# A change to a kernel

A Trainium2 kernel in Tile. Each change is traced through the code before it is run; then its result is given, and at the end why.

## The inputs

From the reference program:

~~~python
kernel_name = 'mk_recurrent_d1_jaxref_r4_78e0d2'
~~~

The reference program's inputs, by name, type and shape:

~~~text
L0_attn_x: float32 [8, 512, 512]
L0_attn_Wq: float32 [512, 512]
L0_attn_Wk: float32 [512, 512]
L0_attn_Wv: float32 [512, 512]
L0_attn_Wo: float32 [512, 512]
L0_attn_Wg1: float32 [512, 32]
L0_attn_Wg2: float32 [32, 512]
L0_attn_norm_weight: float32 [512]
L0_ffn_gate_w: float32 [16, 512]
L0_ffn_Wg: float32 [16, 512, 128]
L0_ffn_Wu: float32 [16, 512, 128]
L0_ffn_Wd: float32 [16, 128, 512]
L0_ffn_sWg: float32 [512, 128]
L0_ffn_sWu: float32 [512, 128]
L0_ffn_sWd: float32 [128, 512]
L0_ffn_shared_gate_w: float32 [512, 1]
~~~

## The kernel

This version passes the check below. Parts that the changes do not touch are left out, as marked.

~~~python
from contextlib import ExitStack, contextmanager, nullcontext
import numpy as np
import concourse.bass as bass
import concourse.tile as tile
from concourse import mybir
from concourse._compat import with_exitstack
from concourse.ap import dram_disjoint_views
F32 = mybir.dt.float32
F16 = mybir.dt.float16
I32 = mybir.dt.int32
U32 = mybir.dt.uint32
U16 = mybir.dt.uint16
AF = mybir.ActivationFunctionType
ALU = mybir.AluOpType
AX = mybir.AxisListType
P = 128
B, N, D = 8, 512, 512
H, HD = 16, 32
G, HG = 4, 4
C = 128
NC = N // C
NT = B * NC
KC = D // P
E, F, TOPK = 16, 128, 4
EA = E + 1
RK = HD
Q = 32
LN_EPS, RMS_EPS = 1e-5, 1e-6
BASE = 10000.0
NB = (B * N * TOPK + E * (P - 1)) // P
WE = KC * 2 * F + D
TMP = 4
FIRST = 2
NBQ = -(-NB // 4)
SURE = B * N * TOPK // P + E // 2
QUAD = 4
LATE = 4
GROUP = 16
SWAP = [(i + HD // 2) % HD for i in range(HD)]
def shape_constants():
# ... lines 41 to 52 left out
    c["carry"] = np.tile(c["lamc"][:, :, None, None] * (np.arange(NC - 1) > 0), (1, 1, HD, 1))
# ... lines 54 to 56 left out
    c["cos"] = np.tile(np.cos(ang), (2 * HG, 1))
    c["sin"] = np.tile(np.concatenate([-np.sin(ang), np.sin(ang)], axis=0), (HG, 1))
# ... lines 59 to 67 left out
    c["iota_e"] = np.tile(np.arange(E), (P, 1))
    c["reset"] = np.tile((np.arange(NT) > 0)[None], (P, E)).reshape(P, E * NT)
# ... lines 70 to 76 left out
def tile_block(ctx: ExitStack, tc: tile.TileContext, a: dict, out: bass.AP):
    nc = tc.nc
    PSUM = bass.MemoryType.PSUM
    x = a["x"]
    dram = ctx.enter_context(tc.tile_pool(name="dram", bufs=1, space=bass.MemoryType.DRAM))
    const = ctx.enter_context(tc.tile_pool(name="const", bufs=1))
    pp = ctx.enter_context(tc.tile_pool(name="pp", bufs=1, space=PSUM))
    def bank(tag, name):
        return pp.tile([P, 512], F32, tag=tag, name=name, bufs={"a": 4, "k": 1, "m": 1, "d": 2}[tag])
    xn_d = dram.tile([B * N, 2 * (D + E)], U16, name="xn_d", tag="xn_d")
    xT_d = [dram.tile([P, KC * N], F32, name=f"xT_d{b}", tag=f"xT_d{b}") for b in range(B)]
    sh_d = [dram.tile([N, D], F32, name=f"sh_d{b}", tag=f"sh_d{b}") for b in range(B)]
    s_d = [dram.tile([N, D], F32, name=f"s_d{b}", tag=f"s_d{b}") for b in range(FIRST)]
    y_d = dram.tile([NB * P, D], F32, name="y_d", tag="y_d")
    at_d = dram.tile([P, TOPK * NT], I32, name="at_d", tag="at_d")
    sg_d = dram.tile([P, NT], F32, name="sg_d", tag="sg_d")
    def load(pool, name, shape, dt=F32):
        t = pool.tile(shape, dt, tag=name, name=name, bufs=1)
        flat = t if len(shape) == 2 else t.rearrange(
            "p a b -> p (a b)" if len(shape) == 3 else "p a b c -> p (a b c)")
        nc.sync.dma_start(flat, a[name])
        return t
    def load_w(pool, name):
        t = pool.tile([P, KC, D], F32, tag=name, name=name, bufs=1)
        nc.sync.dma_start(t, a[name].rearrange("(k p) n -> p k n", p=P))
        return t
    root = const.tile([P, 1], F32, tag="root", name="root")
    nc.vector.memset(root, -0.5)
    eps_rms = const.tile([P, 1], F32, tag="eps_rms", name="eps_rms")
# ... lines 106 to 110 left out
    att = ctx.enter_context(tc.tile_pool(name="att", bufs=1, side="left"))
    scr1 = left.enter_context(tc.tile_pool(name="scr1", bufs=1, side="left"))
    p1 = right.enter_context(tc.tile_pool(name="p1", bufs=1, side="right"))
    xs_of = {}
    def load_x(b):
        t = p1.tile([P, NC, D], F32, tag="x", name=f"x_{b}", bufs=3)
        rows = x[b].rearrange("(t p) d -> p t d", p=P)
        for ts in [slice(i, i + 1) for i in range(NC)] if b == 0 else [slice(0, NC)]:
            nc.sync.dma_start(t[:, ts, :], rows[:, ts, :])
        xs_of[b] = t
# ... lines 121 to 124 left out
    sw = p1.tile([P, WE], F32, tag="sw", name="sw", bufs=1)
# ... lines 126 to 131 left out
    ones = p1.tile([P, P], F32, tag="ones", name="ones")
# ... lines 133 to 149 left out
    w4 = p1.tile([P, NT, TOPK], F32, tag="w4", name="w4")
    sgs = p1.tile([P, NT], F32, tag="sgs", name="sgs")
    posi = p1.tile([P, TOPK, NT], I32, tag="posi", name="posi")
    sp = const.tile([P, 2, TOPK * NT], F16, tag="slot", name="sp")
    eoff = const.tile([P, 2, NBQ], I32, tag="eoff", name="eoff")
    filled = const.tile([P, 1], I32, tag="filled", name="filled")
    def of_block(what, i):
        return eoff[i // NBQ * Q : i // NBQ * Q + 1, what, i % NBQ : i % NBQ + 1]
    idx = p1.tile([P, TOPK, NT], F32, tag="idx", name="idx")
    last_pe = []
    @contextmanager
    def on_pe():
        with tc.issue_after(last_pe[-1]) if last_pe else nullcontext():
            yield
        traced = nc.cur_bb.bb.instructions
        last_pe.append(next(
            i for i in reversed(traced) if i.engine == mybir.EngineType.PE))
    def behind(engine):
        last = next(
            (i for i in reversed(nc.cur_bb.bb.instructions) if i.engine == engine), None)
        return tc.issue_after(last) if last else nullcontext()
    POOL, DVE, ACT = (
        mybir.EngineType.Pool, mybir.EngineType.DVE, mybir.EngineType.Activation)
    xT_of, xT1_of, plT_of, lg_of, h1_of = ({} for _ in range(5))
    oh = p1.tile([P, TOPK, E, NT], F32, tag="oh", name="oh")
    mask = p1.tile([P, E, NT], F32, tag="mask", name="mask")
    def norm(b):
        xs = xs_of[b]
        mv = p1.tile([P, NC, 2], F32, tag="mv", name=f"mv_{b}", bufs=2)
        rstd = p1.tile([P, NC], F32, tag="rstd", name=f"rstd_{b}", bufs=2)
        tiles = [slice(t, t + 1) for t in range(NC)] if b == 0 else [slice(0, NC)]
        def center(ts):
            for t in range(ts.start, ts.stop):
                with behind(DVE):
                    nc.vector.tensor_scalar(
                        xs[:, t, :], xs[:, t, :], mv[:, t, 0:1], rstd[:, t : t + 1],
                        ALU.subtract, ALU.mult)
        for i, ts in enumerate(tiles):
            for t in range(ts.start, ts.stop):
                st = p1.tile([P, 6], F32, tag="st", name=f"st_{b}_{t}", bufs=4)
# ... lines 190 to 205 left out
    def halves(b):
        xs = xs_of[b]
        for t in range(NC):
            hs = p1.tile([P, D], U16, tag="hs", name=f"hs_{b}_{t}", bufs=4)
            with behind(POOL):
                nc.gpsimd.tensor_copy(
                    hs.rearrange("p (h d) -> p h d", h=2),
                    xs[:, t, D // 2 :].bitcast(U16).rearrange("p (d h) -> p h d", h=2))
            g = b * NC + t
            nc.sync.dma_start(xn_d[g * P : (g + 1) * P, D : 2 * D], hs)
    def turn(b):
        xs = xs_of[b]
        if b:
            xT = p1.tile([P, KC, N], F32, tag="xT1", name=f"xT1_{b}", bufs=2)
        else:
            xT = xT_of[b] = att.tile([P, KC, N], F32, tag="xT", name=f"xT_{b}", bufs=1)
# ... lines 222 to 235 left out
    def route_1(b):
        plT = bank("a", f"plT_{b}")
        with on_pe():
            for k in range(KC):
                for t in range(NC):
                    nc.tensor.matmul(
                        plT[t * Q : (t + 1) * Q, :P], lhsT=rt_w[:, k, :],
                        rhs=xT1_of[b][:, k, t * P : (t + 1) * P],
                        start=(k == 0), stop=(k == KC - 1))
        lT = p1.tile([P, P], F32, tag="lT", name=f"lT_{b}", bufs=1)
        nc.scalar.copy(lT, plT[:, :P])
        plT_of[b] = lT
    def route_2(b):
        lT = plT_of.pop(b)
        pl = bank("a", f"pl_{b}")
        with on_pe():
            nc.tensor.transpose(pl[:, :P], lT, ident)
        lg = p1.tile([P, NC, EA], F32, tag="lg", name=f"lg_{b}", bufs=2)
        nc.vector.tensor_copy(lg, pl[:, :P].rearrange("p (t q) -> p t q", q=Q)[:, :, :EA])
        nc.scalar.copy(
            sgs[:, b * NC : (b + 1) * NC],
            pl[:, :P].rearrange("p (t q) -> p t q", q=Q)[:, :, E])
        lg_of[b] = lg
    def route_3(b):
        lg = lg_of.pop(b)
        mx = p1.tile([P, NC, 8], F32, tag="mx", name=f"mx_{b}", bufs=2)
        ix = p1.tile([P, NC, 8], U32, tag="ix", name=f"ix_{b}", bufs=2)
# ... lines 263 to 266 left out
        nc.vector.tensor_copy(
            idx[:, :, bt].rearrange("p r t -> p t r"), ix[:, :, :TOPK])
        nc.vector.tensor_tensor(
            w4[:, bt, :], mx[:, :, :TOPK], mx[:, :, 0:1].to_broadcast([P, NC, TOPK]),
            ALU.subtract)
        for q in range(TOPK):
            nc.vector.tensor_tensor(
                oh[:, q, :, bt], idx[:, q, bt].unsqueeze(1).to_broadcast([P, E, NC]),
                iota_e.unsqueeze(2).to_broadcast([P, E, NC]), ALU.is_equal)
        for q in range(1, TOPK):
            nc.vector.tensor_tensor(
                mask[:, :, bt], mask[:, :, bt] if q > 1 else oh[:, 0, :, bt], oh[:, q, :, bt],
                ALU.add)
    def share_1(b):
        pg = bank("m", f"pg_{b}")
        pu = bank("d", f"pu_{b}")
        for ps, o in ((pg, 0), (pu, F)):
            with on_pe():
# ... lines 285 to 288 left out
        sl = p1.tile([P, N], F32, tag="sl", name=f"sl_{b}", bufs=2)
        nc.scalar.activation(sl, pg, AF.Silu)
        h = p1.tile([P, N], F32, tag="h1", name=f"h1_{b}", bufs=2)
        nc.vector.tensor_tensor(h, sl, pu, ALU.mult)
        h1_of[b] = h
    def share_2(b):
        h = h1_of.pop(b)
        xT1_of.pop(b)
        for t in range(NC):
            sh = p1.tile([P, D], F32, tag="sh1", name=f"sh1_{b}_{t}", bufs=6)
            py = bank("dama"[t], f"pys_{b}_{t}")
            with on_pe():
                nc.tensor.matmul(
                    py, lhsT=h[:, t * P : (t + 1) * P], rhs=sw[:, KC * 2 * F :],
                    start=True, stop=True)
            nc.scalar.copy(sh, py)
            nc.sync.dma_start(sh_d[b][t * P : (t + 1) * P, :], sh)
    def sort():
        nc.scalar.activation(w4, w4, AF.Exp)
        den = p1.tile([P, NT], F32, tag="den", name="den")
        nc.vector.tensor_reduce(den, w4, axis=AX.X, op=ALU.add)
        nc.vector.reciprocal(den, den)
        nc.vector.tensor_tensor(
            w4, w4, den.unsqueeze(2).to_broadcast([P, NT, TOPK]), ALU.mult)
        nc.scalar.activation(sgs, sgs, AF.Sigmoid)
        nc.sync.dma_start(sg_d, sgs)
        wt = p1.tile([P, NT, E], F32, tag="h1", name="wt", bufs=2)
        wr = p1.tile([P, NT, E], F32, tag="sl", name="wr", bufs=2)
        for r in range(TOPK):
            nc.gpsimd.tensor_tensor(
                wr if r else wt, oh[:, r].rearrange("p e t -> p t e"),
                w4[:, :, r : r + 1].to_broadcast([P, NT, E]), ALU.mult)
            if r:
                nc.gpsimd.tensor_tensor(wt, wt, wr, ALU.add)
        nc.sync.dma_start(
            xn_d[:, 2 * D :].rearrange("(t p) e -> p t e", p=P),
            wt.bitcast(U16))
        mf = mask.rearrange("p e t -> p (e t)")
        total = p1.tile([P, E * NT], F32, tag="lT", name="total", bufs=1)
        at = p1.tile([P, E, NT], F32, tag="at", name="at")
        af = at.rearrange("p e t -> p (e t)")
        for to, by, name in ((total, ones, "total"), (af, tri, "before")):
            ps = bank("a", f"p{name}")
            with on_pe():
                nc.tensor.matmul(ps, lhsT=by, rhs=mf, start=True, stop=True)
            nc.scalar.copy(to, ps)
        yield
        incl = p1.tile([P, E, NT], F32, tag="incl", name="incl")
        fl = incl.rearrange("p e t -> p (e t)")
        with behind(DVE):
            nc.vector.tensor_tensor_scan(fl, reset, total, 0.0, ALU.mult, ALU.add)
        ci = p1.tile([P, E], I32, tag="ci", name="ci")
        with behind(DVE):
            nc.vector.tensor_scalar(ci, incl[:, :, NT - 1], float(P - 1), None, ALU.add)
        with behind(DVE):
            nc.vector.tensor_scalar(ci, ci, 7, None, ALU.logical_shift_right)
        nb = p1.tile([P, E], F32, tag="nb", name="nb")
        with behind(DVE):
            nc.vector.tensor_copy(nb, ci)
        end = p1.tile([P, E], F32, tag="end", name="end")
        with behind(DVE):
            nc.vector.tensor_tensor_scan(end, ones[:, :E], nb, 0.0, ALU.mult, ALU.add)
        with behind(DVE):
            nc.vector.tensor_copy(filled, end[:, E - 1 : E])
        with behind(DVE):
            nc.vector.tensor_tensor(nb, end, nb, ALU.subtract)
        with behind(DVE):
            nc.vector.tensor_scalar(nb, nb, float(P), None, ALU.mult)
        yield
        with behind(DVE):
            nc.vector.tensor_tensor(fl, fl, total, ALU.subtract)
        with behind(DVE):
            nc.vector.tensor_tensor(af, af, fl, ALU.add)
        with behind(DVE):
            nc.vector.tensor_tensor(at, at, nb.unsqueeze(2).to_broadcast([P, E, NT]), ALU.add)
        yield
        oa = p1.tile([P, TOPK, E, NT], F32, tag="x", name="oa", bufs=3)
        pos = p1.tile([P, TOPK, NT], F32, tag="pos", name="pos")
        bl = p1.tile([P, 2, TOPK, NT], I32, tag="bl", name="bl")
        for r in range(TOPK):
            nc.gpsimd.tensor_tensor(oa[:, r], oh[:, r], at, ALU.mult)
            with behind(DVE):
                nc.vector.tensor_reduce(
                    pos[:, r], oa[:, r].rearrange("p e t -> p t e"), axis=AX.X, op=ALU.add)
            with behind(DVE):
                nc.vector.tensor_copy(posi[:, r], pos[:, r])
            with behind(DVE):
                nc.vector.tensor_scalar(bl[:, 0, r], posi[:, r], P - 1, None, ALU.bitwise_and)
            with behind(DVE):
                nc.vector.tensor_scalar(bl[:, 1, r], posi[:, r], 7, None, ALU.logical_shift_right)
            with behind(DVE):
                nc.vector.tensor_copy(
                    sp.rearrange("p w (r t) -> p w r t", t=NT)[:, :, r], bl[:, :, r])
            yield
        nc.sync.dma_start(at_d, posi.rearrange("p r t -> p (r t)"))
        cm = p1.tile([P, NBQ, E], F32, tag="xT1", name="cm", bufs=2)
        with behind(DVE):
            nc.vector.tensor_tensor(
                cm, end.unsqueeze(1).to_broadcast([P, NBQ, E]),
                iota_b.unsqueeze(2).to_broadcast([P, NBQ, E]), ALU.is_le)
        ef = p1.tile([P, NBQ], F32, tag="ef", name="ef")
        with behind(DVE):
            nc.vector.tensor_reduce(ef, cm, axis=AX.X, op=ALU.add)
        with behind(DVE):
            nc.vector.tensor_scalar(eoff[:, 0], ef, float(E - 1), float(WE), ALU.min, ALU.mult)
        with behind(DVE):
            nc.vector.tensor_scalar(eoff[:, 1], ef, float(E - 1), float(D), ALU.min, ALU.add)
        yield
    def table(room):
# ... lines 398 to 400 left out
        def part(*shape):
            n = int(np.prod(shape))
            free[0] += n
            flat = half[:, free[0] - n : free[0]]
            return flat.rearrange("p (q j) -> p q j", j=QUAD) if len(shape) == 2 else (
                flat.rearrange("p (u q j) -> p u q j", u=quads, j=QUAD))
        homes = [(part(quads, P, QUAD), part(quads, NB, QUAD))]
# ... lines 408 to 413 left out
        acc = room[:, free[0] // 2 :][:, :NB]
        nc.gpsimd.iota(
            count, [[1, NB], [0, QUAD]], base=0, channel_multiplier=0,
            allow_small_or_imprecise_dtypes=True)
        def rows(of, n):
            return of.rearrange("p (u j) -> p u j", j=QUAD).unsqueeze(2).to_broadcast(
                [P, of.shape[-1] // QUAD, n, QUAD])
        def make(i):
            place, block = homes[i // GROUP % 2]
            for u in range(0, quads, 2):
                us = slice(u, u + 2)
                lists = slice(i + u * QUAD, i + (u + 2) * QUAD)
                def counts(n):
                    return count[:, :n].unsqueeze(1).to_broadcast([P, 2, n, QUAD])
                nc.vector.tensor_tensor(
                    place[:, us], counts(P), rows(sp[:, 0, lists], P), ALU.is_equal)
                if u == 0:
                    nc.vector.tensor_tensor(
                        place[:, us], place[:, us], rows(half_token[:, lists.start % NT :][
                            :, : 2 * QUAD], P), ALU.mult)
                nc.vector.tensor_tensor(
                    block[:, us], counts(NB), rows(sp[:, 1, lists], NB), ALU.is_equal)
        def number(i, some):
            place = homes[i // GROUP % 2][0]
            for j in range(max(some[0], GROUP // 2), some[1]):
                row = place[:, j // QUAD, :, j % QUAD]
                t = (i + j) % NT
                nc.scalar.activation(row, row, AF.Copy, scale=token[:, t : t + 1])
# ... lines 442 to 472 left out
        t = const.tile([P, NB], I32, tag="slot", name="slot")
# ... lines 474 to 476 left out
    def home(b):
        return other[0] if other and (b - FIRST) % 2 else att
    def load_xT(b):
        xT = home(b).tile([P, KC, N], F32, tag="xT", name=f"xT_{b}", bufs=1)
        nc.sync.dma_start(xT.rearrange("p k n -> p (k n)"), xT_d[b])
        xT_of[b] = xT
    slots = []
    scr = [scr1]
    v_of, on_of, kT_of, qT_of, qd_of, sc_of, st_of, g1_of, rs_of, kd_of = ({} for _ in range(10))
    between = [lambda: None]
    kept, carry, blocked = [], [], []
    def value(b, t):
        if t == 0:
            v_of[b] = att.tile([P, NC, D], F32, tag="v", name=f"v_{b}", bufs=2)
        pv = bank("d" if t % 2 else "m", f"pv_{b}_{t}")
        for k in range(KC):
            with on_pe():
                nc.tensor.matmul(
                    pv, lhsT=xT_of[b][:, k, t * P : (t + 1) * P], rhs=wv[:, k, :],
                    start=(k == 0), stop=(k == KC - 1))
            between[0]()
        nc.scalar.copy(v_of[b][:, t, :], pv)
    def gate_1(b):
        pg1 = bank("a", f"pg1_{b}")
        with on_pe():
            for k in range(KC):
                for t in range(NC):
                    nc.tensor.matmul(
                        pg1[t * Q : (t + 1) * Q, :P], lhsT=wg1[:, k, :],
                        rhs=xT_of[b][:, k, t * P : (t + 1) * P],
                        start=(k == 0), stop=(k == KC - 1))
        g1_of[b] = att.tile([P, P], F32, tag="tmp", name=f"g1_{b}", bufs=TMP)
        nc.scalar.copy(g1_of[b], pg1[:, :P])
    def gate_2(b, tiles=range(NC)):
        if 0 in tiles:
            on_of[b] = home(b).tile([P, G, N], F32, tag="on", name=f"on_{b}", bufs=1)
        g1 = g1_of[b]
        p2s = {t: bank("a", f"p2_{b}_{t}") for t in tiles}
        with on_pe():
            for g in range(G):
                for t in tiles:
                    tq = slice(t * Q, (t + 1) * Q)
                    nc.tensor.matmul(
                        p2s[t][:, g * P : (g + 1) * P], lhsT=wg2[tq, g * P : (g + 1) * P],
                        rhs=g1[tq, :], start=True, stop=True)
        for t in tiles:
            nc.scalar.activation(
                on_of[b][:, :, t * P : (t + 1) * P],
                p2s[t].rearrange("p (g n) -> p g n", n=P), AF.Sigmoid)
        if NC - 1 in tiles:
            g1_of.pop(b)
    def product(b, g, n, w, tag):
        ps = bank(tag, f"p{n}_{b}_{g}")
        for k in range(KC):
            with on_pe():
                nc.tensor.matmul(
                    ps, lhsT=w[:, k, g * P : (g + 1) * P], rhs=xT_of[b][:, k, :],
                    start=(k == 0), stop=(k == KC - 1))
            between[0]()
        return ps
    def rotated(b, g, n, w, ps=None):
        if ps is None:
            ps = product(b, g, n, w, "m" if n == "k" else "d")
        s = att.tile([P, N], F32, tag="tmp", name=f"s{n}_{b}_{g}", bufs=TMP)
        nc.scalar.activation(s, ps, AF.Silu)
        w_ = att.tile([P, N], F32, tag="tmp", name=f"sw{n}_{b}_{g}", bufs=TMP)
        nc.vector.stream_shuffle(w_, s, SWAP)
        r = att.tile([P, N], F32, tag=f"{n}T", name=f"{n}T_{b}_{g}", bufs=2)
        nc.vector.tensor_tensor(r, s, cos, ALU.mult)
        nc.vector.tensor_tensor(w_, w_, sin, ALU.mult)
        nc.vector.tensor_tensor(r, r, w_, ALU.add)
        return r
    def key(b, g, ps=None):
        kT_of[g] = rotated(b, g, "k", wk, ps)
    def query(b, g):
        qT_of[g] = rotated(b, g, "q", wq)
    def by_token(b, g):
        if not kept:
            kept.append(bank("k", f"pk_{b}_{g}"))
        pk = kept[0]
        with on_pe():
            for c in range(NC - 1):
                nc.tensor.transpose(
                    pk[:, c * P : (c + 1) * P], kT_of[g][:, c * C : (c + 1) * C], ident)
        kd = scr[0].tile([P, NC - 1, HG, HD], F32, tag="kd", name=f"kd_{b}_{g}")
        by_chunk = pk[:, : (NC - 1) * P].rearrange("p (c h d) -> p c h d", c=NC - 1, d=HD)
        for j in range(HG):
            nc.scalar.activation(
                kd[:, :, j, :], by_chunk[:, :, j, :], AF.Copy,
                scale=dk[:, g * HG + j : g * HG + j + 1])
        kd_of[g] = pk[:, (NC - 1) * P :], kd
    def scores(b, g):
        pkv, kd = kd_of.pop(g)
        states = pkv[:, : (NC - 1) * HD].rearrange(
            "p (e c) -> p c e" if carry else "p (c e) -> p c e", e=HD)
        with on_pe():
            for c in range(NC - 1):
                for j in range(HG):
                    h = g * HG + j
                    nc.tensor.matmul(
                        states[j * HD : (j + 1) * HD, c, :], lhsT=kd[:, c, j, :],
                        rhs=v_of[b][:, c, h * HD : (h + 1) * HD], start=True, stop=True)
        kT, qT = kT_of.pop(g), qT_of.pop(g)
        sc_of[g] = []
        pss = [bank("a", f"ps_{b}_{g}_{j}") for j in range(HG)]
        with on_pe():
            for c in range(NC):
                cs = slice(c * C, (c + 1) * C)
                for j in range(HG):
                    hs = slice(j * HD, (j + 1) * HD)
                    nc.tensor.matmul(
                        pss[j][:, cs], lhsT=kT[hs, cs], rhs=qT[hs, cs], start=True, stop=True)
        st = scr[0].tile([P, (NC - 1) * HD], F32, tag="state", name=f"state_{b}_{g}")
        if carry:
            nc.vector.tensor_tensor_scan(
                st, carry[0][:, g, :], pkv[:, : (NC - 1) * HD], 0.0, ALU.mult, ALU.add)
            st_of[g] = blocked[g % 2]
            for j in range(HG):
                hs = slice(j * HD, (j + 1) * HD)
                nc.scalar.copy(
                    st_of[g][hs, :, hs], st[hs].rearrange("p (e c) -> p c e", e=HD))
        else:
            st_of[g] = st = st.rearrange("p (c e) -> p c e", e=HD)
            nc.vector.tensor_copy(st[:, 0], states[:, 0])
            for c in range(1, NC - 1):
                nc.vector.scalar_tensor_tensor(
                    st[:, c], st[:, c - 1], lamc[:, g : g + 1], states[:, c],
                    ALU.mult, ALU.add)
        qd = scr[0].tile([P, NC - 1, C], F32, tag="qd", name=f"qd_{b}_{g}")
        nc.vector.tensor_tensor(
            qd, qT[:, C:].rearrange("p (c t) -> p c t", t=C),
            dq[:, g].unsqueeze(1).to_broadcast([P, NC - 1, C]), ALU.mult)
        qd_of[g] = qd
        for j in range(HG):
            s = scr[0].tile([P, NC, C], F32, tag="sc", name=f"sc_{b}_{g}_{j}", bufs=4)
            nc.vector.tensor_tensor(
                s, pss[j].rearrange("p (c t) -> p c t", t=C),
                dmask[:, g * HG + j].unsqueeze(1).to_broadcast([P, NC, C]), ALU.mult)
            sc_of[g].append(s)
    def output(b, g):
        po = bank("d", f"po_{b}_{g}")
        st, qd, sc = st_of.pop(g), qd_of.pop(g), sc_of.pop(g)
        with on_pe():
            for c in range(1, NC):
                if carry:
                    nc.tensor.matmul(
                        po[:, c * C : (c + 1) * C], lhsT=st[:, c - 1, :], rhs=qd[:, c - 1, :],
                        start=(c == 1), stop=False)
                for j in range(0 if carry else HG):
                    hs = slice(j * HD, (j + 1) * HD)
                    nc.tensor.matmul(
                        po[hs, c * C : (c + 1) * C], lhsT=st[hs, c - 1, :], rhs=qd[hs, c - 1, :],
                        start=(c == 1), stop=False)
            for c in range(NC):
                for j in range(HG):
                    h = g * HG + j
                    nc.tensor.matmul(
                        po[j * HD : (j + 1) * HD, c * C : (c + 1) * C],
                        lhsT=v_of[b][:, c, h * HD : (h + 1) * HD],
                        rhs=sc[j][:, c], start=False, stop=(c == NC - 1))
        nc.vector.tensor_tensor(on_of[b][:, g, :], po, on_of[b][:, g, :], ALU.mult)
    def squares(b):
        pr = bank("d" if carry else "a", f"pr_{b}")
        for g in range(G):
            sq = scr[0].tile([P, N], F32, tag="sc", name=f"sq_{b}_{g}", bufs=4)
            nc.scalar.activation(sq, on_of[b][:, g, :], AF.Square)
            with on_pe():
                for c in range(NC):
                    nc.tensor.matmul(
                        pr[c * Q : (c + 1) * Q, :C], lhsT=sel[:, H - HG - g * HG :][:, :Q],
                        rhs=sq[:, c * C : (c + 1) * C], start=(g == 0), stop=(g == G - 1))
        rs = scr[0].tile([P, C], F32, tag="rs", name=f"rs_{b}") if carry else att.tile(
            [P, C], F32, tag="tmp", name=f"rs_{b}", bufs=TMP)
        nc.scalar.activation(rs, pr[:, :C], AF.Sqrt, bias=eps_rms, scale=1.0)
        rs_of[b] = rs
    def inverse(b):
        nc.vector.reciprocal(rs_of[b], rs_of[b])
    def normed(b):
        pbs = [bank("a", f"pb_{b}_{c}") for c in range(NC)]
        rs = rs_of.pop(b)
        with on_pe():
            for g in range(G):
                for c in range(NC):
                    cq = slice(c * Q, c * Q + H)
                    nc.tensor.matmul(
                        pbs[c][:, g * C : (g + 1) * C], lhsT=wge[cq, g * P : (g + 1) * P],
                        rhs=rs[cq, :], start=True, stop=True)
        for c in range(NC):
            oc = on_of[b][:, :, c * C : (c + 1) * C]
            nc.vector.tensor_tensor(
                oc, oc, pbs[c].rearrange("p (g t) -> p g t", t=C), ALU.mult)
    def project(b, t):
        pw = bank("d", f"pw_{b}_{t}")
        with on_pe():
            for g in range(G):
                nc.tensor.matmul(
                    pw, lhsT=on_of[b][:, g, t * P : (t + 1) * P], rhs=wo[:, g, :],
                    start=(g == 0), stop=(g == G - 1))
        return pw
    def enter(b, step=lambda: None, ps=None):
        key(b, 0, ps)
        step()
        query(b, 0)
        step()
        key(b, 1)
        step()
        by_token(b, 0)
        query(b, 1)
        step()
    def sequence(b, step, projected, before=None, defer=False, also=lambda: None):
        n = b + 1
        def project_tiles(q, ts):
            if q is not None:
                for t in ts:
                    projected(q, t, project(q, t))
        fill = ([], [], [0], [1], [2], [3], [], [])
        for g in range(G):
            if g == 0 and before is not None:
                squares(before)
            scores(b, g)
            if g == 0 and before is not None:
                inverse(before)
            step()
            if g + 2 < G:
                key(b, g + 2)
            else:
                value(n, 2 * (g - 2))
            if g + 1 < G:
                by_token(b, g + 1)
            project_tiles(before, fill[2 * g])
            step()
            if g + 2 < G:
                query(b, g + 2)
                if g + 3 == G and n not in xT_of:
                    load_xT(n)
            if g + 2 == G:
                value(n, 1)
            if g == 0 and b not in on_of:
                gate_2(b)
            if g == 0 and before is not None:
                normed(before)
            project_tiles(before, fill[2 * g + 1])
            if fill[2 * g + 1] == [NC - 1]:
                on_of.pop(before, None)
            output(b, g)
            if defer and g + 2 == G:
                gate_1(n)
            step()
        v_of.pop(b)
        if n == FIRST:
            gate_1(n)
            squares(b)
            inverse(b)
            value(n, 3)
            normed(b)
            return
        if defer:
            gate_2(n)
            value(n, 3)
            step()
            key(n, 0)
            query(n, 0)
            key(n, 1)
            by_token(n, 0)
            step()
            query(n, 1)
            step()
            return
        value(n, 3)
        also()
        squares(b)
        step()
        inverse(b)
        key(n, 0)
        also()
        query(n, 0)
        normed(b)
        also()
        step()
        key(n, 1)
        by_token(n, 0)
        query(n, 1)
        also()
        gate_1(n)
        project_tiles(b, [0, 1])
        also()
        project_tiles(b, [2, 3])
        also()
        on_of.pop(b)
        step()
    def last_sequence(b, step, projected, before):
        pbs_of, sums = {}, []
        def squares_of(g):
            sq = scr[0].tile([P, N], F32, tag="sq", name=f"sq_{b}_{g}", bufs=2)
            nc.scalar.activation(sq, on_of[b][:, g, :], AF.Square)
            pr = bank("k" if g + 1 == G else "a", f"pr_{b}_{g}")
            with on_pe():
                for c in range(NC):
                    nc.tensor.matmul(
                        pr[c * Q : (c + 1) * Q, :C], lhsT=sel[:, H - HG - g * HG :][:, :Q],
                        rhs=sq[:, c * C : (c + 1) * C], start=True, stop=True)
            rs = att.tile([P, C], F32, tag="tmp", name=f"rs_{b}_{g}", bufs=TMP)
            nc.scalar.activation(rs, pr[:, :C], AF.Sqrt, bias=eps_rms, scale=1.0)
            nc.vector.reciprocal(rs, rs)
            rs_of[g] = rs
        def normed_of(g):
            rs = rs_of.pop(g)
            pbs = [bank(tag, f"pb_{b}_{g}_{c}")
                   for c, tag in enumerate("mddk" if g + 1 == G else "aaaa")]
            with on_pe():
                for c in range(NC):
                    cq = slice(c * Q, c * Q + H)
                    nc.tensor.matmul(
                        pbs[c][:, :C], lhsT=wge[cq, g * P : (g + 1) * P], rhs=rs[cq, :],
                        start=True, stop=True)
            for c in range(NC):
                oc = on_of[b][:, g, c * C : (c + 1) * C]
                nc.vector.tensor_tensor(oc, oc, pbs[c][:, :C], ALU.mult)
        def add_up(t, groups):
            if t == len(sums):
                sums.append(bank("a", f"pw_{b}_{t}"))
            with on_pe():
                for g in groups:
                    nc.tensor.matmul(
                        sums[t], lhsT=on_of[b][:, g, t * P : (t + 1) * P], rhs=wo[:, g, :],
                        start=(g == 0), stop=(g == G - 1))
        def project_before(t):
            projected(before, t, project(before, t))
        for g in range(G):
            if g == 0:
                squares(before)
            scores(b, g)
            if g == 0:
                inverse(before)
            step()
            if g + 2 < G:
                key(b, g + 2)
            if g > 1:
                project_before(2 * g - 3)
            if g:
                squares_of(g - 1)
            if g + 1 < G:
                by_token(b, g + 1)
            step()
            if g + 2 < G:
                query(b, g + 2)
            if g == 0:
                normed(before)
            if g in (1, 2):
                project_before(2 * g - 2)
                normed_of(g - 1)
            output(b, g)
            step()
        kept.clear()
        add_up(0, (0, 1))
        normed_of(G - 2)
        add_up(1, (0, 1))
        squares_of(G - 1)
        step()
        add_up(2, (0, 1))
        add_up(0, (2,))
        add_up(1, (2,))
        normed_of(G - 1)
        step()
        add_up(3, (0,))
        add_up(0, (3,))
        projected(b, 0, sums[0])
        add_up(3, (1,))
        add_up(1, (3,))
        projected(b, 1, sums[1])
        add_up(2, (2,))
        add_up(2, (3,))
        projected(b, 2, sums[2])
        add_up(3, (2, 3))
        projected(b, 3, sums[3])
        step()
    def spill(b, t, pw):
        s = att.tile([P, D], F32, tag="tmp", name=f"so_{b}_{t}", bufs=TMP)
        nc.scalar.copy(s, pw)
        nc.sync.dma_start(s_d[b][t * P : (t + 1) * P, :], s)
    def first():
        for b in range(B):
# ... lines 859 to 883 left out
    halves(0)
    xs_of.pop(0)
    load_x(3)
    pieces = first()
    for _ in range(5):
        next(pieces)
    for g in range(G):
        nc.vector.tensor_scalar(wo[:, g, :], wo[:, g, :], nw[:, g : g + 1], None, ALU.mult)
    given = 0
    def along():
        nonlocal given
        given += 9
        while given >= 5:
            given -= 5
            next(pieces, None)
    for t in range(NC):
        value(0, t)
        if 0 < t < 3:
            (gate_1, gate_2)[t - 1](0)
        along()
    along()
    enter(0, along)
    sequence(0, along, spill, also=lambda: next(sorting, None))
    for _ in sorting:
        pass
    right.close()
    exps = right.enter_context(
        tc.tile_pool(name="exps", bufs=1, side="right", reuse_waits="tile"))
    wexp = exps.tile([P, EA - 1, WE], F32, tag="wexp", name="wexp")
    wflat = wexp.rearrange("p e w -> p (e w)")
    for e in range(E - LATE):
        nc.sync.dma_start(wexp[:, e, :], a["experts"][:, e, :])
    none = att.tile([P, D], F32, tag="tmp", name="none", bufs=TMP)
    nc.gpsimd.memset(none, 0.0)
    for i in range(SURE, NB):
        nc.sync.dma_start(y_d[i * P : (i + 1) * P, :], none)
    filling = table(wflat[:, (E - LATE) * WE :])
    next(filling)
    between[0] = lambda: next(filling, None)
    sequence(1, lambda: None, spill)
    for _ in filling:
        pass
    between[0] = lambda: None
    slot = slots[0]
    for e in range(E - LATE // 2, E):
        nc.scalar.dma_start(wexp[:, e, :], a["experts"][:, e, :])
    left.close()
    blkp = left.enter_context(
        tc.tile_pool(name="blkp", bufs=1, side="left", reuse_waits="tile"))
    ROW = 2 * (D + E)
    span = [0, SURE]
    more = att.tile([P, 2 * NC * D], U16, tag="v", name="more", bufs=2)
    homes = [blkp.tile([P, ROW], U16, tag=f"xg{j}", name=f"xg{j}") for j in range(4)]
    homes += [more[:, j * ROW : (j + 1) * ROW] for j in range(3)]
    pls = [att.tile([P, 2, KC, P], U16, tag="kT", name=f"pl{j}", bufs=2) for j in range(2)]
    KP = KC // 2
    pt_of, xt_of, off_of, h_of, hT_of, done, gone, ahead = {}, {}, {}, {}, {}, [], [], []
    def row(i):
        return homes[i % len(homes)]
    def gather(i):
        if i < span[1]:
            nc.gpsimd.indirect_dma_start(
                out=row(i), out_offset=None, in_=xn_d,
                in_offset=bass.IndirectOffsetOnAxis(ap=slot[:, i : i + 1], axis=0))
    def turned(i):
        return pls[i % 2][:, i // 2 % 2]
    def turn_rows(i):
        if i < span[1]:
            nc.sync.dma_start_transpose(turned(i), row(i)[:, D : 2 * D])
    def transpose_x(i):
        if i < span[1]:
            pt_of[i] = bank("a", f"pt_{i}")
            for k in range(KP):
                nc.tensor.transpose(
                    pt_of[i][:, k * P : (k + 1) * P],
                    row(i).bitcast(F32)[:, k * P : (k + 1) * P], ident)
    def join(i):
        if i < span[1]:
            xt = att.tile([P, KC, P], F32, tag="qT", name=f"xt_{i}", bufs=2)
            nc.scalar.copy(
                xt[:, :KP, :].rearrange("p k t -> p (k t)"), pt_of.pop(i)[:, : KP * P])
            nc.scalar.copy(
                xt[:, KP:, :].bitcast(U16).rearrange("p k (t h) -> p h k t", h=2),
                turned(i).rearrange("p (h k) t -> p h k t", h=2))
            xt_of[i] = xt
    def gate_up(i):
# ... lines 970 to 983 left out
        sl = blkp.tile([P, F], F32, tag="sl", name=f"slb_{i}", bufs=2)
# ... lines 985 to 987 left out
    def transpose_h(i):
        if not span[0] <= i < span[1]:
            return
        ph = bank("a", f"ph_{i}")
        done.append(nc.tensor.transpose(ph[:, :P], h_of.pop(i), ident).ins)
        hT = blkp.tile([F, P], F32, tag="hT", name=f"hT_{i}", bufs=2)
        nc.vector.tensor_copy(hT, ph[:, :P])
        hT_of[i] = hT
    def down(i):
        if not span[0] <= i < span[1]:
            return
        py = bank("d", f"py_{i}")
# ... lines 1000 to 1007 left out
        y = att.tile([P, D], F32, tag="tmp", name=f"y_{i}", bufs=TMP)
# ... lines 1009 to 1022 left out
    with behind(ACT):
        join(0)
    def blocks(others=lambda i: None):
        for i in range(span[0], span[1] + 2):
            turn_rows(i + 2)
            join(i + 1)
            gate_up(i)
            others(i)
            transpose_x(i + 2)
            transpose_h(i - 1)
            down(i - 2)
            gather(i + 4)
    blocks(lambda i: gate_2(FIRST, [i - 2, i - 1]) if i in (2, 4) else None)
    ahead.append(product(FIRST, 0, "k", wk, "k"))
    _, (count,) = nc.values_load_multi_w_load_instructions(
        filled[:1, :1], min_val=0, max_val=NB,
        skip_runtime_bounds_check_because="the lists fill at most NB blocks")
# ... lines 1040 to 1052 left out
    scr2 = left.enter_context(
        tc.tile_pool(name="scr2", bufs=1, side="left", reuse_waits="tile"))
    comb = right.enter_context(
        tc.tile_pool(name="comb", bufs=1, side="right", reuse_waits="tile"))
    place = comb.tile([P, TOPK, NT], I32, tag="place", name="place")
    nc.sync.dma_start(place.rearrange("p r t -> p (r t)"), at_d)
    sg = comb.tile([P, NT], F32, tag="sg", name="sg")
    nc.sync.dma_start(sg, sg_d)
    def mixture(b, t):
        g = b * NC + t
        m = comb.tile([P, D], F32, tag="m", name=f"m_{b}_{t}", bufs=12)
        nc.sync.dma_start(m, sh_d[b][t * P : (t + 1) * P, :])
        s = None
        if b < FIRST:
            s = comb.tile([P, D], F32, tag="s", name=f"s_{b}_{t}", bufs=4)
            nc.sync.dma_start(s, s_d[b][t * P : (t + 1) * P, :])
        ys = []
        for r in range(TOPK):
            yg = comb.tile([P, D], F32, tag="yg", name=f"yg_{b}_{t}_{r}", bufs=14)
# ... lines 1072 to 1091 left out
        yield
        if s is not None:
            last(b, t, m, s)
        else:
            m_of[b, t] = m
    def last(b, t, m, s):
        xo = comb.tile([P, D], F32, tag="xo", name=f"xo_{b}_{t}", bufs=4)
        nc.sync.dma_start(xo, x[b, t * P : (t + 1) * P, :])
        if (b, t) == (B - 1, NC - 1):
            for cols in (slice(0, D // 2), slice(D // 2, D)):
                with behind(DVE):
                    nc.vector.tensor_tensor(m[:, cols], m[:, cols], s[:, cols], ALU.mult)
                with behind(DVE):
                    nc.vector.tensor_tensor(xo[:, cols], xo[:, cols], m[:, cols], ALU.add)
                nc.sync.dma_start(out[b, t * P : (t + 1) * P, cols], xo[:, cols])
            return
        with behind(DVE):
            nc.vector.tensor_tensor(m, m, s, ALU.mult)
        def add():
            with behind(POOL):
                nc.gpsimd.tensor_tensor(xo, xo, m, ALU.add)
            nc.sync.dma_start(out[b, t * P : (t + 1) * P, :], xo)
        if b + 1 == B:
            add()
        else:
            late.append((steps[0], add))
    m_of, active, late, steps = {}, [], [], [0, 0]
    waiting = [(q, t) for q in range(FIRST) for t in range(NC)]
    tiles = []
    for b in range(FIRST, B):
        tiles += [(b, t) for t in range(NC)]
        tiles += waiting[:2]
        waiting = waiting[2:]
    def advance():
        if steps[1] < len(tiles) and steps[0] * 5 >= steps[1] * 11:
            active.append(mixture(*tiles[steps[1]]))
            steps[1] += 1
        steps[0] += 1
        while late and late[0][0] + 1 < steps[0]:
            late.pop(0)[1]()
        order = active[:]
        while order:
            f = order.pop(0)
            if next(f, f) is f:
                active.remove(f)
            order.reverse()
    def finish(b, t, pw):
        while (b, t) not in m_of:
            advance()
        last(b, t, m_of.pop((b, t)), pw)
    scr[0] = scr2
    carry.append(load(comb, "carry", [P, G, HD * (NC - 1)]))
    for j in range(2):
        blocked.append(comb.tile([P, NC - 1, P], F32, tag=f"blocked{j}", name=f"blocked{j}"))
        nc.gpsimd.memset(blocked[j], 0.0)
    other.append(comb)
    enter(FIRST, ps=ahead[0])
    for b in range(FIRST, B):
        if b + 1 < B:
            load_xT(b + 1)
            sequence(b, advance, finish, b - 1 if b > FIRST else None, True)
        else:
            last_sequence(b, advance, finish, b - 1)
    while active or late or steps[1] < len(tiles):
        advance()
    right.close()
    left.close()
def kernel(
    L0_attn_x, L0_attn_Wq, L0_attn_Wk, L0_attn_Wv, L0_attn_Wo, L0_attn_Wg1, L0_attn_Wg2,
    L0_attn_norm_weight, L0_ffn_gate_w, L0_ffn_Wg, L0_ffn_Wu, L0_ffn_Wd, L0_ffn_sWg, L0_ffn_sWu,
    L0_ffn_sWd, L0_ffn_shared_gate_w,
):
    import concourse.bacc as bacc
    from concourse.bass_utils import run_bass_kernel_spmd
    def arr(v):
        return np.asarray(v)
    def by_rows(w):
        w = arr(w)
        lead = w.shape[:-2]
        return np.moveaxis(w.reshape(*lead, KC, P, F), -3, -2)
    def side_by_side(g, u, d):
        gu = np.concatenate([by_rows(g), by_rows(u)], axis=-1)
        return np.concatenate([gu.reshape(*gu.shape[:-2], KC * 2 * F), arr(d)], axis=-1)
    routed = side_by_side(L0_ffn_Wg, L0_ffn_Wu, L0_ffn_Wd)
    shared = side_by_side(L0_ffn_sWg, L0_ffn_sWu, L0_ffn_sWd)
    experts = np.concatenate([routed, shared[None]], axis=0).transpose(1, 0, 2)
    rt = np.zeros((D, Q), dtype=np.float32)
    rt[:, :E] = arr(L0_ffn_gate_w).T
# ... lines 1180 to 1189 left out
    given["wg2"] = np.tile(arr(L0_attn_Wg2), (P // RK, 1))
    wge = np.zeros((P // Q, Q, D), dtype=np.float32)
    wge[:, :H] = given.pop("exp")
    given["wge"] = wge.reshape(P, D)
    nc = bacc.Bacc("TRN2", target_bir_lowering=False, num_devices=1)
    arrays, aps = {}, {}
    for name, v in given.items():
        v = np.ascontiguousarray(v)
        arrays[f"in_{name}"] = v
        aps[name] = nc.dram_tensor(
            f"in_{name}", v.shape, mybir.dt.from_np(v.dtype), kind="ExternalInput").ap()
    out = nc.dram_tensor("out_0", (B, N, D), F32, kind="ExternalOutput").ap()
    with tile.TileContext(nc) as tc:
        tile_block(tc, aps, out)
    r = run_bass_kernel_spmd(nc, [arrays], core_ids=[0])
    return r.results[0]["out_0"]
~~~

## The check

Each version is built for the chip and then run in the instruction-level simulator with its race detector on. The run must end, and the outputs must be finite and agree with the reference within bounds. A version can fail by a data race, a semaphore race, a deadlock, NaN or inf, wrong values, a read of memory that it has not written, or a refusal by the build. The simulator fills memory that was never written with NaN and refuses most reads of bytes that still belong to an earlier tile. Tile gives a tile its slot at its first write; tiles of one tag take their slots in the order in which the code first writes them, while other ready work may be reordered; a deadlock over slots is found when the kernel is built.

## Change 1, to the kernel above

~~~diff
--- before.py
+++ after.py
@@ -304,25 +304,6 @@
             nc.scalar.copy(sh, py)
             nc.sync.dma_start(sh_d[b][t * P : (t + 1) * P, :], sh)
     def sort():
-        nc.scalar.activation(w4, w4, AF.Exp)
-        den = p1.tile([P, NT], F32, tag="den", name="den")
-        nc.vector.tensor_reduce(den, w4, axis=AX.X, op=ALU.add)
-        nc.vector.reciprocal(den, den)
-        nc.vector.tensor_tensor(
-            w4, w4, den.unsqueeze(2).to_broadcast([P, NT, TOPK]), ALU.mult)
-        nc.scalar.activation(sgs, sgs, AF.Sigmoid)
-        nc.sync.dma_start(sg_d, sgs)
-        wt = p1.tile([P, NT, E], F32, tag="h1", name="wt", bufs=2)
-        wr = p1.tile([P, NT, E], F32, tag="sl", name="wr", bufs=2)
-        for r in range(TOPK):
-            nc.gpsimd.tensor_tensor(
-                wr if r else wt, oh[:, r].rearrange("p e t -> p t e"),
-                w4[:, :, r : r + 1].to_broadcast([P, NT, E]), ALU.mult)
-            if r:
-                nc.gpsimd.tensor_tensor(wt, wt, wr, ALU.add)
-        nc.sync.dma_start(
-            xn_d[:, 2 * D :].rearrange("(t p) e -> p t e", p=P),
-            wt.bitcast(U16))
         mf = mask.rearrange("p e t -> p (e t)")
         total = p1.tile([P, E * NT], F32, tag="lT", name="total", bufs=1)
         at = p1.tile([P, E, NT], F32, tag="at", name="at")
@@ -380,6 +361,25 @@
                 nc.vector.tensor_copy(
                     sp.rearrange("p w (r t) -> p w r t", t=NT)[:, :, r], bl[:, :, r])
             yield
+        nc.scalar.activation(w4, w4, AF.Exp)
+        den = p1.tile([P, NT], F32, tag="den", name="den")
+        nc.vector.tensor_reduce(den, w4, axis=AX.X, op=ALU.add)
+        nc.vector.reciprocal(den, den)
+        nc.vector.tensor_tensor(
+            w4, w4, den.unsqueeze(2).to_broadcast([P, NT, TOPK]), ALU.mult)
+        nc.scalar.activation(sgs, sgs, AF.Sigmoid)
+        nc.sync.dma_start(sg_d, sgs)
+        wt = p1.tile([P, NT, E], F32, tag="h1", name="wt", bufs=2)
+        wr = p1.tile([P, NT, E], F32, tag="sl", name="wr", bufs=2)
+        for r in range(TOPK):
+            nc.gpsimd.tensor_tensor(
+                wr if r else wt, oh[:, r].rearrange("p e t -> p t e"),
+                w4[:, :, r : r + 1].to_broadcast([P, NT, E]), ALU.mult)
+            if r:
+                nc.gpsimd.tensor_tensor(wt, wt, wr, ALU.add)
+        nc.sync.dma_start(
+            xn_d[:, 2 * D :].rearrange("(t p) e -> p t e", p=P),
+            wt.bitcast(U16))
         nc.sync.dma_start(at_d, posi.rearrange("p r t -> p (r t)"))
         cm = p1.tile([P, NBQ, E], F32, tag="xT1", name="cm", bufs=2)
         with behind(DVE):
@@ -636,7 +636,7 @@
                         rhs=sc[j][:, c], start=False, stop=(c == NC - 1))
         nc.vector.tensor_tensor(on_of[b][:, g, :], po, on_of[b][:, g, :], ALU.mult)
     def squares(b):
-        pr = bank("d" if carry else "a", f"pr_{b}")
+        pr = bank("a", f"pr_{b}")
         for g in range(G):
             sq = scr[0].tile([P, N], F32, tag="sc", name=f"sq_{b}_{g}", bufs=4)
             nc.scalar.activation(sq, on_of[b][:, g, :], AF.Square)
@@ -683,19 +683,10 @@
         by_token(b, 0)
         query(b, 1)
         step()
-    def sequence(b, step, projected, before=None, defer=False, also=lambda: None):
+    def sequence(b, step, projected, also=lambda: None):
         n = b + 1
-        def project_tiles(q, ts):
-            if q is not None:
-                for t in ts:
-                    projected(q, t, project(q, t))
-        fill = ([], [], [0], [1], [2], [3], [], [])
         for g in range(G):
-            if g == 0 and before is not None:
-                squares(before)
             scores(b, g)
-            if g == 0 and before is not None:
-                inverse(before)
             step()
             if g + 2 < G:
                 key(b, g + 2)
@@ -703,7 +694,6 @@
                 value(n, 2 * (g - 2))
             if g + 1 < G:
                 by_token(b, g + 1)
-            project_tiles(before, fill[2 * g])
             step()
             if g + 2 < G:
                 query(b, g + 2)
@@ -711,16 +701,9 @@
                     load_xT(n)
             if g + 2 == G:
                 value(n, 1)
-            if g == 0 and b not in on_of:
+            if g == 0:
                 gate_2(b)
-            if g == 0 and before is not None:
-                normed(before)
-            project_tiles(before, fill[2 * g + 1])
-            if fill[2 * g + 1] == [NC - 1]:
-                on_of.pop(before, None)
             output(b, g)
-            if defer and g + 2 == G:
-                gate_1(n)
             step()
         v_of.pop(b)
         if n == FIRST:
@@ -729,18 +712,6 @@
             inverse(b)
             value(n, 3)
             normed(b)
-            return
-        if defer:
-            gate_2(n)
-            value(n, 3)
-            step()
-            key(n, 0)
-            query(n, 0)
-            key(n, 1)
-            by_token(n, 0)
-            step()
-            query(n, 1)
-            step()
             return
         value(n, 3)
         also()
@@ -758,12 +729,46 @@
         query(n, 1)
         also()
         gate_1(n)
-        project_tiles(b, [0, 1])
-        also()
-        project_tiles(b, [2, 3])
-        also()
+        for ts in (range(NC // 2), range(NC // 2, NC)):
+            for t in ts:
+                projected(b, t, project(b, t))
+            also()
         on_of.pop(b)
         step()
+    def rolling(b, step, projected, before):
+        n = b + 1
+        def project_before(t):
+            if before is not None:
+                projected(before, t, project(before, t))
+        for g in range(G):
+            scores(b, g)
+            step()
+            ahead = (b, g + 2) if g + 2 < G else (n, g + 2 - G)
+            key(*ahead)
+            if g == 0 and before is not None:
+                squares(before)
+                inverse(before)
+            if g:
+                project_before((0, 2, 3)[g - 1])
+            if g + 1 == G:
+                on_of.pop(before, None)
+                gate_2(n)
+            step()
+            value(n, g)
+            by_token(*((b, g + 1) if g + 1 < G else (n, 0)))
+            query(*ahead)
+            if g == 1 and n + 1 < B:
+                load_xT(n + 1)
+            step()
+            if g == 0 and before is not None:
+                normed(before)
+            if g == 1:
+                project_before(1)
+            output(b, g)
+            if g + 2 == G:
+                gate_1(n)
+            step()
+        v_of.pop(b)
     def last_sequence(b, step, projected, before):
         pbs_of, sums = {}, []
         def squares_of(g):
@@ -803,11 +808,7 @@
         def project_before(t):
             projected(before, t, project(before, t))
         for g in range(G):
-            if g == 0:
-                squares(before)
             scores(b, g)
-            if g == 0:
-                inverse(before)
             step()
             if g + 2 < G:
                 key(b, g + 2)
@@ -815,6 +816,9 @@
                 project_before(2 * g - 3)
             if g:
                 squares_of(g - 1)
+            else:
+                squares(before)
+                inverse(before)
             if g + 1 < G:
                 by_token(b, g + 1)
             step()
@@ -898,8 +902,8 @@
             next(pieces, None)
     for t in range(NC):
         value(0, t)
-        if 0 < t < 3:
-            (gate_1, gate_2)[t - 1](0)
+        if t == 1:
+            gate_1(0)
         along()
     along()
     enter(0, along)
@@ -1146,12 +1150,10 @@
         nc.gpsimd.memset(blocked[j], 0.0)
     other.append(comb)
     enter(FIRST, ps=ahead[0])
+    load_xT(FIRST + 1)
     for b in range(FIRST, B):
-        if b + 1 < B:
-            load_xT(b + 1)
-            sequence(b, advance, finish, b - 1 if b > FIRST else None, True)
-        else:
-            last_sequence(b, advance, finish, b - 1)
+        (rolling if b + 1 < B else last_sequence)(
+            b, advance, finish, b - 1 if b > FIRST else None)
     while active or late or steps[1] < len(tiles):
         advance()
     right.close()
~~~

### Trace

**Step 1. The diff in order.**
- `sort`: the softmax block (`w4`, `den`, `sgs`, `wt`, `wr`, DMAs to `sg_d` and `xn_d`) moves behind the four-trip `r` loop. Tags `den`, `h1`, `sl`.
- `squares`: `pr` always takes bank tag "a".
- `sequence`: loses `before` and `defer`. `gate_2(b)` runs unconditionally at g=0, and the projections become a loop.
- `rolling`: new body for b=2..6. Tags xT, v, on, kT, qT, kd, state, qd, sc, rs, tmp; banks a, k, m, d.
- `last_sequence`: `squares(before)` and `inverse(before)` move from before `scores(b, 0)` to after it.
- Startup: `gate_2(0)` now comes from `sequence(0)`.
- Main loop: `load_xT(FIRST + 1)` once, then `rolling` or `last_sequence`.

**Step 2. The moved sort block.** Does something read `w4` or `wt` rows too early, or lose its inputs? Between the old and new places the printed code writes neither `oh`, `w4` nor `sgs`. The `xn_d` tail is read by `gather`, far behind `for _ in sorting: pass`, which also precedes `right.close()`. `wt` and `wr` are one tile each on two-slot tags, and `h1_of` was the earlier user. The start of `sorting` is in left-out lines, but the printed order holds.

**Step 3. Later `gate_2(0)`.** `g1_0` keeps one of the four "tmp" slots through `enter(0)`. Each `rotated` needs `s` and `w_`, two slots, and both die at `nc.vector.tensor_tensor(r, r, w_, ALU.add)`. Three slots remain when any free slot may be taken, so each pair fits. `on_of[0]` is created at g=0 before `output(0, 0)` reads it. `sequence(1)` finds `g1_of[1]` from `gate_1(n)` in `sequence(0)`.

**Step 4. `rolling`, keys and inputs.** For b=2: g=0 makes key (2,2), g=1 makes (2,3), g=2 makes (3,0), g=3 makes (3,1). Each follows `scores(b, g)`, whose pops leave one live kT and one live qT in two slots. `by_token` takes (2,1), (2,2), (2,3), (3,0), all present in `kT_of`. `xT_3` comes from the new load before the loop. At g=1 `load_xT(4)` goes to `att`, after query (2,3), the last reader of `xT_2`. At b=6, n+1=8 loads nothing. These lookups all resolve.

**Step 5. v and on.** `v_3` is allocated at g=0 beside `v_2` on two slots; `v_2` is last read in `output(2, 3)`, before `v_4` is wanted in the next block. For b=3, tiles of `before`=2 are projected as 0 and 1 at g=1, 2 at g=2, 3 at g=3, then `gate_2(4)` writes the one-slot "on" of `att`. `home(4)` equals `home(2)`, and its readers stand earlier. For b=2, `on_of.pop(None, None)` is harmless.

**Step 6. Mixture slots.** `rolling` steps 16 times a block, and a mixture starts every 11/5 steps. Can "m" exceed 12 slots before `finish` frees one? At step 69 (b=6, before tile 0 of b=5), 31 tiles are started: held are 4 of b=5, 4 of b=6 and 3 of b=7, so 11. The 32nd starts after that `finish` has released one. The count stays within 12.

**Step 7. The "sc" tag.** How many slots does `squares(before)` find in its new place? `scores(b, 0)` runs `s = scr[0].tile([P, NC, C], F32, tag="sc", name=f"sc_{b}_{g}_{j}", bufs=4)` for j=0..3. All four are kept in `sc_of[0]`, and their only reader is `output(b, 0)`, through `rhs=sc[j][:, c]`.

For b=2, `before` is None, so nothing extra asks for the tag: four written, four read at `output(2, g)`, then four more.

For b=3, g=0 the code order is `scores(3, 0)`, `key(3, 2)`, `squares(2)`, …, `normed(2)`, `output(3, 0)`. `squares(2)` opens with `sq = scr[0].tile([P, N], F32, tag="sc", name=f"sq_{b}_{g}", bufs=4)`. `scr[0]` is `scr2` for both, so `sq_2_0` is the fifth live tile of a four-slot tag. Its first write, the `AF.Square` activation, must wait for a release of one of `sc_3_0_0..3`.

**Step 8. Can `output(3, 0)` run ahead and release one?** Its matmuls are inside `on_pe()`, which adds `tc.issue_after(last_pe[-1])`. Each PE group is therefore ordered behind the previous one. The chain is squares matmuls of `sq_2_0`, later groups, `normed(2)`, then `output(3, 0)`. The squares matmul needs `sq_2_0` as `rhs`. So `sq_2_0` waits for `output(3, 0)`, and `output(3, 0)` waits on PE behind the reader of `sq_2_0`. That is a cycle. The Trainium skill's tensor engine page says matmuls start and complete in program order, so the queue offers no escape.

**Step 9. Can `sq_2_0` be written before the `sc_3_0` tiles?** Tiles of one tag are first written in code order, and the four `sc` tiles come first. Another route would be a different slot or tag, but both calls name "sc" with `bufs=4`. In the version before, `squares(before)` preceded `scores(b, 0)`: the four `sq` tiles were read by their own matmuls, and `scores` then reused the slots. The new order removes that.

**Step 10. Remaining places.** `last_sequence` has the same order at g=0: `scores(7, 0)` fills "sc", then `squares(6)` asks for a fifth, ahead of `output(7, 0)`. In `sequence`, `squares(b)` follows `output(b, 3)`, so "sc" is free there. The `pr` bank "a" in `squares(2)` follows the four `pss` banks, which DVE frees in `scores` without PE, so banks add no cycle. `carry` and `blocked` are untouched.

**Step 11. Weighing.** The "sc" cycle is independent of timing: four slots, five live tiles, and a PE chain that orders the release behind the demand. It should be met at b=3 when the build schedules slots, before any simulation. No race or wrong value found ranks ahead of it. The forecast is a deadlock reported by the build.

Verdict before the run: it deadlocks (chance of passing: 3 in 100).

### Result

The version deadlocked.

~~~text
DeadlockException: Deadlock detected!
Tile xT_5_8671 (needed by I-8672, InstDMACopy from kernel.py::481) is waiting for a slot of tag 'xT' of pool 'comb' (bufs=1); all of that tag's slots are held by xT_3_7704.
Tile xo_2_2_8803 (needed by I-8804, InstDMACopy from kernel.py::1103) is waiting for a slot of tag 'xo' of pool 'comb' (bufs=4); all of that tag's slots are held by xo_0_0_8438, xo_0_1_8537, xo_2_0_8628, xo_2_1_8694.
Tile m_4_0_8897 (needed by I-8898, InstDMACopy from kernel.py::1068) is waiting for a slot of tag 'm' of pool 'comb' (bufs=12); all of that tag's slots are held by m_0_0_8061, m_0_1_8152, m_0_2_8675, m_0_3_8807, m_2_0_7754, m_2_1_7834, m_2_2_7908, m_2_3_7978, m_3_0_8297, m_3_1_8385, m_3_2_8479, m_3_3_8599.
Tile s_1_0_9359 (needed by I-9360, InstDMACopy from kernel.py::1072) is waiting for a slot of tag 's' of pool 'comb' (bufs=4); all of that tag's slots are held by s_0_0_8063, s_0_1_8154, s_0_2_8677, s_0_3_8809.
Tile xT_6_9425 (needed by I-9426, InstDMACopy from kernel.py::481) is waiting for a slot of tag 'xT' of pool 'att' (bufs=1); all of that tag's slots are held by xT_4_7945.
Tile sq_2_0_8411 (needed by I-8412, InstActivation from kernel.py::642) is waiting for a slot of tag 'sc' of pool 'scr2' (bufs=4); all of that tag's slots are held by sc_3_0_0_8376, sc_3_0_1_8378, sc_3_0_2_8380, sc_3_0_3_8382.
Tile qd_3_1_8588 (needed by I-8589, InstTensorTensor from kernel.py::606) is waiting for a slot of tag 'qd' of pool 'scr2' (bufs=1); all of that tag's slots are held by qd_3_0_8374.
If the tiles on a line above must be live at the same time, raise bufs= for their tag or give some of them another tag.
  line 1204, in kernel: with tile.TileContext(nc) as tc:
~~~

## Trying a fix

Steps 7 to 9 found it, and step 10 its twin in `last_sequence`: `sq_2_0` waits on tag `sc` of `scr2` (`bufs=4`), held by `sc_3_0_0` to `sc_3_0_3`, which `output(3, 0)` releases only behind the squares matmuls on TensorE.

~~~diff
--- before.py
+++ after.py
@@ -639,5 +639,7 @@
         pr = bank("a", f"pr_{b}")
         for g in range(G):
-            sq = scr[0].tile([P, N], F32, tag="sc", name=f"sq_{b}_{g}", bufs=4)
+            sq = scr[0].tile(
+                [P, N], F32, tag="sq" if carry else "sc", name=f"sq_{b}_{g}",
+                bufs=2 if carry else 4)
             nc.scalar.activation(sq, on_of[b][:, g, :], AF.Square)
             with on_pe():
~~~

With `carry` set, the squares take the two-slot tag `sq` that `last_sequence` already gives `scr2`, so no space is added, and each slot is freed by its own matmuls. This serves `rolling` and `last_sequence` in the new order; `scr1` keeps `sc`. The risk is a second slot wait behind the first: `m` reaches 12 of 12, while `xT`, `on`, `kT`, `qd` and the banks recount clean. Chance of passing: 87 in 100.

The patched version passed the check.

The run bears out the forecast: no second slot wait appeared, though the patched version was not run on a chip. The patch cures the fault and keeps the change's order. It gives up some room: with `carry` set, at most two `sq` tiles of `squares` are live, where tag `sc` offered four slots. The same line serves `last_sequence`; no run tested that place alone.

## Why change 1 failed

The rule comes from the code: a slot wait closes a cycle when the release of every tile that holds one of the tag's slots stands, in a forced order, behind the first write or a reader of the waiting tile. Here `tc.issue_after(last_pe[-1])` forces it. Before the change `squares(before)` ran ahead of `scores(b, 0)`, so its own matmuls freed the `sc` slots before the scores needed them.

On a chip. The build stops while the instructions are being ordered, so no program exists and nothing reaches a chip.

The trace in hindsight. The forecast was right. Steps 7 and 8 decided it.

Step 6 has one false statement: "The 32nd starts after that `finish` has released one". `last` puts the reader of `m` into `late`. `finish` runs with `steps[0]` at 69, the 32nd mixture starts in call 70, and the deferred `add` is issued in call 71. Twelve are then held, which still fits.

Step 1 is wrong on one point: only `squares(before)` stood before `scores(b, 0)` in `last_sequence`; `inverse(before)` already stood after it, and moves only behind the step and the key. The forecast does not rest on it.

Step 3 is loose on one point: `s` has its last reader in `nc.vector.tensor_tensor(r, s, cos, ALU.mult)`, and only `w_` lives until the final add. The slot count there still holds.

Step 10's second place, `squares(6)` after `scores(7, 0)`, is sound, but the message does not show it; the patched version gives it tag `sq` too. The pass of the patched version also settles the doubts of steps 3 to 6 for the checker. Step 2 rested partly on left-out lines.

To carry over. When a call that takes tiles of a shared tag comes behind calls that leave it too few free slots, check whether the instruction that frees a slot is forced, here by `tc.issue_after` on PE, behind the first write or a reader of the new tile.
